# A change to a kernel

A Trainium2 kernel in Tile for eight cores. Each change is traced through the code before it is run; then its result is given, and at the end why.

## The inputs

From the reference program:

~~~python
kernel_name = 'mk_seq_postln_d1_jaxref_r8_5bcde5'
_drawn_inputs = setup_float32
def setup_float32(seed: int=0):
    np.random.seed(seed)
    _w = jnp.asarray
    def _L0_attn_setup():
        import jax, jax.numpy as jnp
        import numpy as np
        HEADS = 64
        DIM_HEAD = 64
        SCALE = DIM_HEAD ** (-0.5)
        EPS = 1e-06
        key = jax.random.key(0)
        ks = jax.random.split(key, 6)
        b, s, dim = (2, 512, 128)
        inner = HEADS * DIM_HEAD
        std = 0.02
        return {'x': jax.random.normal(ks[0], (b, s, dim), dtype=jnp.float32), 'Wq': jax.random.normal(ks[1], (dim, inner), dtype=jnp.float32) * std, 'Wk': jax.random.normal(ks[2], (dim, inner), dtype=jnp.float32) * std, 'Wv': jax.random.normal(ks[3], (dim, inner), dtype=jnp.float32) * std, 'Wo': jax.random.normal(ks[4], (inner, dim), dtype=jnp.float32) * std, 'bo': jnp.zeros((dim,), dtype=jnp.float32)}
    _L0_attn_in = _L0_attn_setup()
    def _L0_ffn_setup():
        import jax, jax.numpy as jnp
        import numpy as np
        BLOCK = 16
        _GRID = jnp.array([0.0, 0.5, 1.0, 1.5, 2.0, 3.0, 4.0, 6.0], dtype=jnp.float32)
        _MID = jnp.array([0.25, 0.75, 1.25, 1.75, 2.5, 3.5, 5.0], dtype=jnp.float32)
        def fp4_quant_dequant(x):
            shape = x.shape
            xb = x.reshape(shape[:-1] + (shape[-1] // BLOCK, BLOCK))
            scale = jnp.max(jnp.abs(xb), axis=-1, keepdims=True) / 6.0
            scale = jnp.maximum(scale, jnp.float32(1e-12))
            xn = xb / scale
            idx = jnp.searchsorted(_MID, jnp.abs(xn))
            q = _GRID[idx] * jnp.sign(xn) * scale
            return q.reshape(shape)
        def fp4_linear(x, w):
            xq = fp4_quant_dequant(x)
            wq = fp4_quant_dequant(w)
            return jnp.einsum('bsk,nk->bsn', xq, wq)
        key = jax.random.key(0)
        k1, k2, k3, k4 = jax.random.split(key, 4)
        H, I = (128, 352)
        x = jax.random.normal(k1, (4, 512, H), dtype=jnp.float32)
        w_gate = jax.random.normal(k2, (I, H), dtype=jnp.float32) * 0.02
        w_up = jax.random.normal(k3, (I, H), dtype=jnp.float32) * 0.02
        w_down = jax.random.normal(k4, (H, I), dtype=jnp.float32) * 0.02
        return {'x': x, 'w_gate': w_gate, 'w_up': w_up, 'w_down': w_down}
    _L0_ffn_in = _L0_ffn_setup()
    _d = {'L0_attn_x': _L0_attn_in['x'], 'L0_attn_Wq': _L0_attn_in['Wq'], 'L0_attn_Wk': _L0_attn_in['Wk'], 'L0_attn_Wv': _L0_attn_in['Wv'], 'L0_attn_Wo': _L0_attn_in['Wo'], 'L0_attn_bo': _L0_attn_in['bo'], 'L0_ffn_w_gate': _L0_ffn_in['w_gate'], 'L0_ffn_w_up': _L0_ffn_in['w_up'], 'L0_ffn_w_down': _L0_ffn_in['w_down']}
    _x0 = _d['L0_attn_x']
    _d['L0_attn_x'] = jax.random.normal(jax.random.fold_in(jax.random.key(0), 1), (32, 256, 128), dtype=_x0.dtype)
    del _x0
    return _d
def setup_float32(seed=0):
    import zlib
    import numpy as np
    out = dict(_drawn_inputs(seed))
    spreads = {'L0_attn_bo': (0.0, 0.1)}
    factors = {'L0_attn_Wk': 5.071, 'L0_ffn_w_gate': 5.777, 'L0_ffn_w_up': 5.683, 'L0_ffn_w_down': 5.703}
    for name, (base, spread) in spreads.items():
        noise = np.random.default_rng([zlib.crc32(name.encode()), seed]).standard_normal(out[name].shape)
        drawn = base * np.exp(spread * noise) if base else spread * noise
        out[name] = jnp.asarray(drawn.astype(out[name].dtype))
    for name, factor in factors.items():
        out[name] = (out[name] * factor).astype(out[name].dtype)
    return out
def setup_inputs():
    return {k: jnp.asarray(v).astype(jnp.bfloat16) for k, v in setup_float32(0).items()}
~~~

## The kernel

This version passes the check below.

~~~python
from contextlib import ExitStack
import concourse.bass as bass
from concourse import masks, mybir
dt = mybir.dt
ACT = mybir.ActivationFunctionType
ALU = mybir.AluOpType
AX = mybir.AxisListType
F32, BF, FH, I32 = dt.float32, dt.bfloat16, dt.float16, dt.int32
NCH = 4
H = 64
GROUPS = [7, 7, 7, 7, 6, 6, 6, 6, 6, 6]
def input_shard_spec():
    return {"L0_attn_x": (("core_a", "core_b", "hbm"), None, None)}
def kernel(tc, ins, outs):
    nc = tc.nc
    ins = {k: v[tuple([slice(None)] * len(v.shape))] for k, v in ins.items()}
    x = ins["L0_attn_x"].flatten_outer_dims()
    out = outs[0][:, :, :].flatten_outer_dims()
    with ExitStack() as st:
        cst = st.enter_context(tc.tile_pool(name="cst", bufs=1))
        big = st.enter_context(tc.tile_pool(name="big", bufs=2))
        wrk = st.enter_context(tc.tile_pool(name="wrk", bufs=2))
        ps = st.enter_context(tc.tile_pool(name="ps", bufs=1, space=bass.MemoryType.PSUM))
        xn = cst.tile([128, NCH, 2, 128], BF, name="xn")
        nc.sync.dma_start(out=xn[:], in_=x.rearrange("(c p u) d -> p c u d", p=128, u=2))
        W = {}
        for nm in ("Wk", "Wv", "Wq"):
            W[nm] = cst.tile([128, 4096], BF, name=nm)
            for s in range(4):
                nc.sync.dma_start(out=W[nm][:, s * 1024:(s + 1) * 1024], in_=ins["L0_attn_" + nm][:, s * 1024:(s + 1) * 1024])
        Wo2 = cst.tile([128, 64, 128], BF, name="Wo2")
        wo = ins["L0_attn_Wo"].rearrange("(i j) n -> i j n", i=64)
        nc.sync.dma_start(out=Wo2[0:64], in_=wo)
        nc.sync.dma_start(out=Wo2[64:128], in_=wo)
        wraw = cst.tile([128, 1120], BF, name="wraw")
        nc.gpsimd.memset(wraw[96:128, 256:384], 0.0)
        nc.gpsimd.memset(wraw[96:128, 640:768], 0.0)
        for k, nm in enumerate(("L0_ffn_w_gate", "L0_ffn_w_up")):
            v = wraw[:, k * 384:(k + 1) * 384].rearrange("p (t d) -> p t d", d=128)
            nc.scalar.dma_start(out=v[:, 0:2], in_=ins[nm][0:256, :].rearrange("(t p) d -> p t d", p=128))
            nc.scalar.dma_start(out=v[0:96, 2], in_=ins[nm][256:352, :])
        nc.scalar.dma_start(out=wraw[:, 768:1120], in_=ins["L0_ffn_w_down"][:, :])
        bo_b = cst.tile([128, 128], BF, name="bo_b")
        nc.scalar.dma_start(out=bo_b[:], in_=ins["L0_attn_bo"].unsqueeze(0).to_broadcast([128, 128]))
        ident = cst.tile([128, 128], BF, name="ident")
        masks.make_identity(nc, ident[:])
        identh = cst.tile([128, 128], FH, name="identh")
        nc.vector.tensor_copy(out=identh[:], in_=ident[:])
        ident64 = cst.tile([128, 128], FH, name="ident64")
        nc.vector.tensor_scalar(out=ident64[:], in0=ident[:], scalar1=1.0 / 64, scalar2=None, op0=ALU.mult)
        xb = cst.tile([128, NCH, 2, 128], F32, name="xb")
        nc.gpsimd.tensor_tensor(out=xb[:], in0=xn[:], in1=bo_b[:].unsqueeze(1).unsqueeze(1).to_broadcast([128, NCH, 2, 128]), op=ALU.add)
        nhalf = cst.tile([128, 2], F32, name="nhalf")
        nc.gpsimd.memset(nhalf[:], -0.5)
        xT = cst.tile([128, NCH, 2, 128], BF, name="xT")
        def xtrans():
            for c in range(NCH):
                tp = ps.tile([128, 2, 128], BF, name="tp", tag="pj", bufs=4)
                for u in range(2):
                    nc.tensor.transpose(tp[:, u], xn[:, c, u], ident[:])
                nc.scalar.copy(out=xT[:, c], in_=tp[:])
        def quant(src, n, outt, tag, eng):
            nb = n // 16
            s3 = src.rearrange("p (b k) -> p b k", k=16)
            am = wrk.tile([128, nb], F32, name="am" + tag)
            nc.vector.tensor_reduce(out=am[:], in_=s3, axis=AX.X, op=ALU.max, apply_absolute_value=True)
            sc = wrk.tile([128, nb], F32, name="sc" + tag)
            nc.vector.tensor_scalar(out=sc[:], in0=am[:], scalar1=(1.0 + 2.0 ** -22) / 6.0, scalar2=1e-12, op0=ALU.mult, op1=ALU.max)
            rc = wrk.tile([128, nb], F32, name="rc" + tag)
            nc.vector.reciprocal(out=rc[:], in_=sc[:])
            v = wrk.tile([128, n], F32, name="v" + tag, tag="qv", bufs=1)
            v3 = v[:].rearrange("p (b k) -> p b k", k=16)
            eng.tensor_tensor(out=v3, in0=s3, in1=rc[:].unsqueeze(2).to_broadcast([128, nb, 16]), op=ALU.mult)
            P = wrk.tile([128, n], I32, name="P" + tag, tag="qP", bufs=1)
            nc.vector.tensor_scalar(out=P[:], in0=v[:].bitcast(I32), scalar1=0x7F800000, scalar2=0x00400000, op0=ALU.bitwise_and, op1=ALU.bitwise_or)
            M = P[:].bitcast(F32)
            nc.vector.tensor_scalar(out=M, in0=M, scalar1=1.5, scalar2=2.0 ** 22, op0=ALU.max, op1=ALU.mult)
            nc.vector.tensor_tensor(out=v[:], in0=v[:], in1=M, op=ALU.add)
            nc.vector.tensor_tensor(out=v[:], in0=v[:], in1=M, op=ALU.subtract)
            b0 = 0
            for o in outt:
                b1 = b0 + o.shape[-1] // 16
                eng.tensor_tensor(out=o.rearrange("p (b k) -> p b k", k=16), in0=v3[:, b0:b1], in1=sc[:, b0:b1].unsqueeze(2).to_broadcast([128, b1 - b0, 16]), op=ALU.mult)
                b0 = b1
        WT = {}
        def weights():
            wq8 = cst.tile([128, 768], FH, name="wq8")
            wd8 = cst.tile([128, 352], BF, name="wd8")
            quant(wraw[:], 1120, [wq8[:], wd8[:]], "w", nc.gpsimd)
            WT["g"] = cst.tile([128, 384], FH, name="WgT")
            WT["u"] = cst.tile([128, 384], FH, name="WuT")
            WT["d"] = cst.tile([128, 3, 128], BF, name="WdT")
            for k, nm in enumerate("gu"):
                tp = ps.tile([128, 384], FH, name="tpw", tag="pj", bufs=4)
                for t in range(3):
                    nc.tensor.transpose(tp[:, t * 128:(t + 1) * 128], wq8[:, k * 384 + t * 128:k * 384 + (t + 1) * 128], identh[:])
                nc.scalar.copy(out=WT[nm][:], in_=tp[:])
            tp = ps.tile([128, 3, 128], BF, name="tpw", tag="pj", bufs=4)
            for t in range(3):
                m = 128 if t < 2 else 96
                nc.tensor.transpose(tp[:m, t], wd8[:, t * 128:t * 128 + m], ident[:])
            nc.scalar.copy(out=WT["d"][:, 0:2], in_=tp[:, 0:2])
            nc.scalar.copy(out=WT["d"][:96, 2], in_=tp[:96, 2])
        def proj(c, wname, h0):
            pj = ps.tile([128, 4, 128], F32, name="pj", tag="pj", bufs=4)
            for k in range(4):
                w = W[wname][:, (h0 + k) * 64:(h0 + k + 1) * 64]
                for s in range(2):
                    nc.tensor.matmul(pj[64 * s:64 * s + 64, k], lhsT=w, rhs=xT[:, c, :, 64 * s:64 * s + 64], start=True, stop=True)
            return pj
        def ln(z, o, eng_out):
            stt = wrk.tile([128, 2, 6], F32, name="bst")
            mv = wrk.tile([128, 2, 2], F32, name="mv")
            for u in range(2):
                nc.vector.bn_stats(out=stt[:, u], in_=z[:, u])
                nc.vector.bn_aggr(out=mv[:, u], in_=stt[:, u])
            rs = wrk.tile([128, 2], F32, name="rs")
            nc.gpsimd.tensor_scalar(out=rs[:], in0=mv[:, :, 1], scalar1=1e-5, scalar2=None, op0=ALU.add)
            nc.gpsimd.tensor_tensor(out=rs[:], in0=rs[:], in1=nhalf[:], op=ALU.pow)
            for u in range(2):
                nc.vector.tensor_scalar(out=o[:, u], in0=z[:, u], scalar1=mv[:, u, 0:1], scalar2=rs[:, u:u + 1], op0=ALU.subtract, op1=ALU.mult)
        ores = [cst.tile([128, 2, 128], BF, name=f"ores{c}") for c in range(NCH)]
        ST = {}
        KD = {c: set(range(0, 16, 2)) for c in range(NCH)}
        VD = {0: set(range(0, 16, 2)), 1: {5, 10}, 2: {5, 10}, 3: {5, 10}}
        ATT = [(0, 7), (7, 7), (14, 7), (21, 7), (28, 6), (34, 6), (40, 6), (46, 6), (52, 6), (58, 6)]
        def kunits(c):
            acc = wrk.tile([128, 4, 128], F32, name="acc")
            accb = wrk.tile([128, 9, 4, 128], FH, name="accb", bufs=1)
            ST["accb", c] = accb
            nd = na = 0
            tot = len(KD[c])
            for g in range(16):
                pj = proj(c, "Wk", g * 4)
                if g in KD[c]:
                    if nd == 0:
                        nc.vector.tensor_scalar(out=acc[:], in0=pj[:], scalar1=0.0, scalar2=None, op0=ALU.max)
                    else:
                        nc.vector.scalar_tensor_tensor(out=acc[:] if nd < tot - 1 else accb[:, 8], in0=pj[:], scalar=0.0, in1=acc[:], op0=ALU.max, op1=ALU.add)
                    nd += 1
                else:
                    nc.scalar.activation(out=accb[:, na], in_=pj[:], func=ACT.Relu)
                    na += 1
                yield
        def ksum(c):
            accb = ST["accb", c]
            kp = ps.tile([128, 128], F32, name="kp", tag="pj", bufs=4)
            n = 9 * 4
            for k in range(n):
                nc.tensor.matmul(kp[:], lhsT=ident64[:], rhs=accb[:, k // 4, k % 4], start=k == 0, stop=k == n - 1)
            nc.scalar.copy(out=ST["V", c][:, 64], in_=kp[:])
        def vunit(c, g):
            V = ST["V", c]
            pj = proj(c, "Wv", g * 4)
            vs = V[:, g * 4:(g + 1) * 4]
            if g in VD[c]:
                nc.vector.tensor_tensor(out=vs, in0=pj[:], in1=V[:, 64:65].to_broadcast([128, 4, 128]), op=ALU.mult)
            else:
                nc.scalar.copy(out=vs, in_=pj[:])
                nc.gpsimd.tensor_tensor(out=vs, in0=vs, in1=V[:, 64:65].to_broadcast([128, 4, 128]), op=ALU.mult)
        def qunit(c, g):
            pj = proj(c, "Wq", g * 4)
            nc.scalar.activation(out=ST["Q", c][:, g * 4:(g + 1) * 4], in_=pj[:], func=ACT.Relu)
        def vq(c):
            ST["V", c] = big.tile([128, 65, 128], FH, name="V")
            ST["Q", c] = big.tile([128, 64, 128], FH, name="Q")
            for g in range(4):
                qunit(c, g)
            yield
            ksum(c)
            for g in range(4):
                vunit(c, g)
            yield
            for b in range(6):
                vunit(c, 4 + 2 * b)
                vunit(c, 5 + 2 * b)
                qunit(c, 4 + 2 * b)
                qunit(c, 5 + 2 * b)
                yield
        def att(c):
            Q, V = ST["Q", c], ST["V", c]
            O = big.tile([128, 64, 2, 64], FH, name="O", bufs=1)
            ST["O", c] = O
            for gi, (s0, n) in enumerate(ATT):
                at = ps.tile([128, 2, 512], F32, name="at", tag="at", bufs=2)
                a4 = at[:, :, 0:455].rearrange("p r (n j) -> p r n j", j=65)
                for s in range(n):
                    for r in range(2):
                        for u in range(2):
                            tk = u * 64 + s0 + s
                            nc.tensor.matmul(a4[64 * u:64 * u + 64, r, s], lhsT=Q[64 * r:64 * r + 64, :, tk], rhs=V[64 * r:64 * r + 64, :, tk], start=True, stop=True)
                rc = wrk.tile([128, 2, 7], F32, name="nrm", bufs=4)
                nc.vector.tensor_scalar(out=rc[:, :, :n], in0=a4[:, :, :n, 64], scalar1=8e-6 / 64, scalar2=None, op0=ALU.add)
                nc.vector.reciprocal(out=rc[:, :, :n], in_=rc[:, :, :n])
                nc.vector.tensor_tensor(
                    out=O[:].rearrange("p j r s -> p r s j")[:, :, s0:s0 + n, :],
                    in0=a4[:, :, :n, 0:64],
                    in1=rc[:, :, :n].unsqueeze(3).to_broadcast([128, 2, n, 64]),
                    op=ALU.mult)
                if gi % 2 == 1:
                    yield
        def wo_part(c):
            y = ps.tile([128, 2, 512], F32, name="y", tag="at", bufs=2)
            ST["y", c] = y
            O = ST["O", c]
            for j in range(64):
                for u in range(2):
                    nc.tensor.matmul(y[:, u, 0:128], lhsT=O[64 * u:64 * u + 64, j].rearrange("p r s -> p (r s)"), rhs=Wo2[64 * u:64 * u + 64, j], start=j == 0, stop=j == 63)
                if j % 16 == 15:
                    yield
        def ffn(c):
            y = ST["y", c]
            z = wrk.tile([128, 2, 128], F32, name="z")
            nc.vector.tensor_tensor(out=z[:], in0=y[:, :, 0:128], in1=xb[:, c], op=ALU.add)
            x1 = wrk.tile([128, 2, 128], F32, name="x1")
            ln(z, x1, nc.vector)
            xq = wrk.tile([128, 256], FH, name="xq")
            quant(x1[:].rearrange("p u d -> p (u d)"), 256, [xq[:]], "x", nc.gpsimd)
            yield
            tp = ps.tile([128, 2, 128], FH, name="tpx", tag="pj", bufs=4)
            for u in range(2):
                nc.tensor.transpose(tp[:, u], xq[:, u * 128:(u + 1) * 128], identh[:])
            xqT = wrk.tile([128, 2, 128], FH, name="xqT")
            nc.scalar.copy(out=xqT[:], in_=tp[:])
            yield
            h = wrk.tile([128, 2, 352], F32, name="h", bufs=1)
            for u in range(2):
                gu = ps.tile([128, 2, 512], F32, name="gu", tag="at", bufs=2)
                nc.tensor.matmul(gu[:, 0, 0:352], lhsT=xqT[:, u], rhs=WT["g"][:, 0:352], start=True, stop=True)
                nc.tensor.matmul(gu[:, 1, 0:352], lhsT=xqT[:, u], rhs=WT["u"][:, 0:352], start=True, stop=True)
                sg = wrk.tile([128, 352], F32, name="sg")
                nc.scalar.activation(out=sg[:], in_=gu[:, 0, 0:352], func=ACT.Silu)
                nc.vector.tensor_tensor(out=h[:, u], in0=gu[:, 1, 0:352], in1=sg[:], op=ALU.mult)
            hq = wrk.tile([128, 2, 352], BF, name="hq", bufs=1)
            quant(h[:].rearrange("p u d -> p (u d)"), 704, [hq[:].rearrange("p u d -> p (u d)")], "h", nc.gpsimd)
            yield
            tp = ps.tile([128, 3, 2, 128], BF, name="tph", tag="pj", bufs=4)
            hqT = wrk.tile([128, 3, 2, 128], BF, name="hqT")
            for u in range(2):
                for t in range(3):
                    m = 128 if t < 2 else 96
                    nc.tensor.transpose(tp[:m, t, u], hq[:, u, t * 128:t * 128 + m], ident[:])
            nc.scalar.copy(out=hqT[:, 0:2], in_=tp[:, 0:2])
            nc.scalar.copy(out=hqT[:96, 2], in_=tp[:96, 2])
            yield
            dn = ps.tile([128, 2, 128], F32, name="dn", tag="pj", bufs=4)
            for u in range(2):
                for t in range(3):
                    m = 128 if t < 2 else 96
                    nc.tensor.matmul(dn[:, u], lhsT=hqT[:m, t, u], rhs=WT["d"][:m, t], start=t == 0, stop=t == 2)
            z2 = wrk.tile([128, 2, 128], F32, name="z2")
            nc.vector.tensor_tensor(out=z2[:], in0=dn[:], in1=x1[:], op=ALU.add)
            ln(z2, ores[c], nc.vector)
        def go(g, n=1):
            for _ in range(n):
                next(g, None)
        with tc.manual_schedule(engines={mybir.EngineType.PE}):
            xtrans()
            for p in range(NCH + 2):
                k = kunits(p) if p < NCH else iter(())
                w = wo_part(p - 2) if p >= 2 else iter(())
                v = vq(p) if p < NCH else iter(())
                a = att(p - 1) if 1 <= p <= NCH else iter(())
                for _ in range(4):
                    go(k, 4)
                    go(w)
                go(k, 9)
                go(w, 9)
                f = ffn(p - 2) if p >= 2 else iter(())
                go(f)
                go(v)
                go(v)
                if p == 0:
                    weights()
                go(f)
                go(a)
                go(v)
                go(f)
                go(a)
                go(v)
                go(v)
                go(a)
                go(v)
                go(f)
                go(a)
                go(v)
                go(f)
                go(a)
                go(v)
                for g in (v, a, f):
                    go(g, 20)
        every = [cst.tile([128, 8, 256], BF, name=f"every{c}") for c in range(NCH)]
        with tc.collective(replica_groups=[list(range(8))], shared_outs=[e[:] for e in every], sems=NCH) as cc:
            for c in range(NCH):
                cc.remote_dma_broadcast_einops(every[c][:], ores[c][:].rearrange("p u d -> p (u d)"), remote_sem=cc.sems[c], repeat="R p f -> S p R f")
            for c in range(NCH):
                cc.wait_inc(cc.sems[c], 16, acquire=[every[c][:]])
        ov = out.rearrange("(r c p u) d -> c p r (u d)", r=8, c=NCH, p=128)
        for c in range(NCH):
            (nc.sync if c % 2 else nc.scalar).dma_start(out=ov[c], in_=every[c][:])
~~~

## The check

Each version is built for the chip and then run in the instruction-level simulator with its race detector on. The run must end, and the outputs must be finite and agree with the reference within bounds. A version can fail by a data race, a semaphore race, a deadlock, NaN or inf, wrong values, a read of memory that it has not written, or a refusal by the build. The simulator fills memory that was never written with NaN and refuses most reads of bytes that still belong to an earlier tile. Tile gives a tile its slot at its first write; tiles of one tag take their slots in the order in which the code first writes them, while other ready work may be reordered; a deadlock over slots is found when the kernel is built.

## Change 1, to the kernel above

~~~diff
--- before.py
+++ after.py
@@ -23,6 +23,8 @@
         ps = st.enter_context(tc.tile_pool(name="ps", bufs=1, space=bass.MemoryType.PSUM))
         xn = cst.tile([128, NCH, 2, 128], BF, name="xn")
         nc.sync.dma_start(out=xn[:], in_=x.rearrange("(c p u) d -> p c u d", p=128, u=2))
+        bo_b = cst.tile([128, 128], BF, name="bo_b")
+        nc.scalar.dma_start(out=bo_b[:], in_=ins["L0_attn_bo"].unsqueeze(0).to_broadcast([128, 128]))
         W = {}
         for nm in ("Wk", "Wv", "Wq"):
             W[nm] = cst.tile([128, 4096], BF, name=nm)
@@ -37,11 +39,9 @@
         nc.gpsimd.memset(wraw[96:128, 640:768], 0.0)
         for k, nm in enumerate(("L0_ffn_w_gate", "L0_ffn_w_up")):
             v = wraw[:, k * 384:(k + 1) * 384].rearrange("p (t d) -> p t d", d=128)
-            nc.scalar.dma_start(out=v[:, 0:2], in_=ins[nm][0:256, :].rearrange("(t p) d -> p t d", p=128))
-            nc.scalar.dma_start(out=v[0:96, 2], in_=ins[nm][256:352, :])
-        nc.scalar.dma_start(out=wraw[:, 768:1120], in_=ins["L0_ffn_w_down"][:, :])
-        bo_b = cst.tile([128, 128], BF, name="bo_b")
-        nc.scalar.dma_start(out=bo_b[:], in_=ins["L0_attn_bo"].unsqueeze(0).to_broadcast([128, 128]))
+            nc.sync.dma_start(out=v[:, 0:2], in_=ins[nm][0:256, :].rearrange("(t p) d -> p t d", p=128))
+            nc.sync.dma_start(out=v[0:96, 2], in_=ins[nm][256:352, :])
+        nc.sync.dma_start(out=wraw[:, 768:1120], in_=ins["L0_ffn_w_down"][:, :])
         ident = cst.tile([128, 128], BF, name="ident")
         masks.make_identity(nc, ident[:])
         identh = cst.tile([128, 128], FH, name="identh")
@@ -71,12 +71,11 @@
             v = wrk.tile([128, n], F32, name="v" + tag, tag="qv", bufs=1)
             v3 = v[:].rearrange("p (b k) -> p b k", k=16)
             eng.tensor_tensor(out=v3, in0=s3, in1=rc[:].unsqueeze(2).to_broadcast([128, nb, 16]), op=ALU.mult)
-            P = wrk.tile([128, n], I32, name="P" + tag, tag="qP", bufs=1)
-            nc.vector.tensor_scalar(out=P[:], in0=v[:].bitcast(I32), scalar1=0x7F800000, scalar2=0x00400000, op0=ALU.bitwise_and, op1=ALU.bitwise_or)
-            M = P[:].bitcast(F32)
-            nc.vector.tensor_scalar(out=M, in0=M, scalar1=1.5, scalar2=2.0 ** 22, op0=ALU.max, op1=ALU.mult)
-            nc.vector.tensor_tensor(out=v[:], in0=v[:], in1=M, op=ALU.add)
-            nc.vector.tensor_tensor(out=v[:], in0=v[:], in1=M, op=ALU.subtract)
+            A = wrk.tile([128, n], F32, name="A" + tag, tag="qP", bufs=1)
+            nc.scalar.activation(out=A[:], in_=v[:], func=ACT.Abs, scale=2.0 ** 22 - 4.0)
+            t = wrk.tile([128, n], F32, name="t" + tag, tag="qt", bufs=1)
+            nc.vector.scalar_tensor_tensor(out=t[:], in0=A[:], scalar=1.5 * 2.0 ** 22, in1=v[:], op0=ALU.max, op1=ALU.subtract)
+            nc.vector.scalar_tensor_tensor(out=v[:], in0=A[:], scalar=1.5 * 2.0 ** 22, in1=t[:], op0=ALU.max, op1=ALU.subtract)
             b0 = 0
             for o in outt:
                 b1 = b0 + o.shape[-1] // 16
@@ -121,93 +120,81 @@
                 nc.vector.tensor_scalar(out=o[:, u], in0=z[:, u], scalar1=mv[:, u, 0:1], scalar2=rs[:, u:u + 1], op0=ALU.subtract, op1=ALU.mult)
         ores = [cst.tile([128, 2, 128], BF, name=f"ores{c}") for c in range(NCH)]
         ST = {}
-        KD = {c: set(range(0, 16, 2)) for c in range(NCH)}
-        VD = {0: set(range(0, 16, 2)), 1: {5, 10}, 2: {5, 10}, 3: {5, 10}}
+        KD = {0: set(range(0, 16, 2)), 1: set(range(0, 16, 2)), 2: {0, 3, 6, 9, 11, 13}, 3: {0, 3, 6, 9, 11, 13}}
+        VD = {0: set(range(0, 16, 2)), 1: {3, 8, 13}, 2: {5, 10}, 3: {2, 6, 10, 13, 15}}
+        QD = {0: set(), 1: set(), 2: set(), 3: set()}
         ATT = [(0, 7), (7, 7), (14, 7), (21, 7), (28, 6), (34, 6), (40, 6), (46, 6), (52, 6), (58, 6)]
-        def kunits(c):
-            acc = wrk.tile([128, 4, 128], F32, name="acc")
-            accb = wrk.tile([128, 9, 4, 128], FH, name="accb", bufs=1)
-            ST["accb", c] = accb
-            nd = na = 0
-            tot = len(KD[c])
-            for g in range(16):
-                pj = proj(c, "Wk", g * 4)
-                if g in KD[c]:
-                    if nd == 0:
-                        nc.vector.tensor_scalar(out=acc[:], in0=pj[:], scalar1=0.0, scalar2=None, op0=ALU.max)
-                    else:
-                        nc.vector.scalar_tensor_tensor(out=acc[:] if nd < tot - 1 else accb[:, 8], in0=pj[:], scalar=0.0, in1=acc[:], op0=ALU.max, op1=ALU.add)
-                    nd += 1
+        def kunit(c, g):
+            if g == 0:
+                ST["acc", c] = wrk.tile([128, 4, 128], F32, name="acc")
+                ST["accb", c] = wrk.tile([128, 11, 4, 128], FH, name="accb", bufs=1)
+            acc, accb = ST["acc", c], ST["accb", c]
+            kd = sorted(KD[c])
+            pj = proj(c, "Wk", g * 4)
+            if g in KD[c]:
+                if g == kd[0]:
+                    nc.vector.tensor_scalar(out=acc[:], in0=pj[:], scalar1=0.0, scalar2=None, op0=ALU.max)
                 else:
-                    nc.scalar.activation(out=accb[:, na], in_=pj[:], func=ACT.Relu)
-                    na += 1
-                yield
+                    nc.vector.scalar_tensor_tensor(out=acc[:] if g != kd[-1] else accb[:, 16 - len(kd)], in0=pj[:], scalar=0.0, in1=acc[:], op0=ALU.max, op1=ALU.add)
+            else:
+                nc.scalar.activation(out=accb[:, g - sum(k < g for k in kd)], in_=pj[:], func=ACT.Relu)
         def ksum(c):
             accb = ST["accb", c]
             kp = ps.tile([128, 128], F32, name="kp", tag="pj", bufs=4)
-            n = 9 * 4
+            n = (17 - len(KD[c])) * 4
             for k in range(n):
                 nc.tensor.matmul(kp[:], lhsT=ident64[:], rhs=accb[:, k // 4, k % 4], start=k == 0, stop=k == n - 1)
-            nc.scalar.copy(out=ST["V", c][:, 64], in_=kp[:])
+            ST["ks", c] = wrk.tile([128, 1, 128], FH, name="ks")
+            nc.scalar.copy(out=ST["ks", c][:, 0], in_=kp[:])
         def vunit(c, g):
+            ks = ST["ks", c]
+            if g == 0:
+                ST["V", c] = big.tile([128, 65, 128], FH, name="V")
+                nc.scalar.copy(out=ST["V", c][:, 64:65], in_=ks[:])
             V = ST["V", c]
             pj = proj(c, "Wv", g * 4)
             vs = V[:, g * 4:(g + 1) * 4]
             if g in VD[c]:
-                nc.vector.tensor_tensor(out=vs, in0=pj[:], in1=V[:, 64:65].to_broadcast([128, 4, 128]), op=ALU.mult)
+                nc.vector.tensor_tensor(out=vs, in0=pj[:], in1=ks[:].to_broadcast([128, 4, 128]), op=ALU.mult)
             else:
                 nc.scalar.copy(out=vs, in_=pj[:])
-                nc.gpsimd.tensor_tensor(out=vs, in0=vs, in1=V[:, 64:65].to_broadcast([128, 4, 128]), op=ALU.mult)
+                nc.gpsimd.tensor_tensor(out=vs, in0=vs, in1=ks[:].to_broadcast([128, 4, 128]), op=ALU.mult)
         def qunit(c, g):
+            if g == 0:
+                ST["Q", c] = big.tile([128, 64, 128], FH, name="Q")
             pj = proj(c, "Wq", g * 4)
-            nc.scalar.activation(out=ST["Q", c][:, g * 4:(g + 1) * 4], in_=pj[:], func=ACT.Relu)
-        def vq(c):
-            ST["V", c] = big.tile([128, 65, 128], FH, name="V")
-            ST["Q", c] = big.tile([128, 64, 128], FH, name="Q")
-            for g in range(4):
-                qunit(c, g)
-            yield
-            ksum(c)
-            for g in range(4):
-                vunit(c, g)
-            yield
-            for b in range(6):
-                vunit(c, 4 + 2 * b)
-                vunit(c, 5 + 2 * b)
-                qunit(c, 4 + 2 * b)
-                qunit(c, 5 + 2 * b)
-                yield
-        def att(c):
+            if g in QD[c]:
+                nc.vector.tensor_scalar(out=ST["Q", c][:, g * 4:(g + 1) * 4], in0=pj[:], scalar1=0.0, scalar2=None, op0=ALU.max)
+            else:
+                nc.scalar.activation(out=ST["Q", c][:, g * 4:(g + 1) * 4], in_=pj[:], func=ACT.Relu)
+        def att(c, gi):
+            s0, n = ATT[gi]
             Q, V = ST["Q", c], ST["V", c]
-            O = big.tile([128, 64, 2, 64], FH, name="O", bufs=1)
-            ST["O", c] = O
-            for gi, (s0, n) in enumerate(ATT):
-                at = ps.tile([128, 2, 512], F32, name="at", tag="at", bufs=2)
-                a4 = at[:, :, 0:455].rearrange("p r (n j) -> p r n j", j=65)
-                for s in range(n):
-                    for r in range(2):
-                        for u in range(2):
-                            tk = u * 64 + s0 + s
-                            nc.tensor.matmul(a4[64 * u:64 * u + 64, r, s], lhsT=Q[64 * r:64 * r + 64, :, tk], rhs=V[64 * r:64 * r + 64, :, tk], start=True, stop=True)
-                rc = wrk.tile([128, 2, 7], F32, name="nrm", bufs=4)
-                nc.vector.tensor_scalar(out=rc[:, :, :n], in0=a4[:, :, :n, 64], scalar1=8e-6 / 64, scalar2=None, op0=ALU.add)
-                nc.vector.reciprocal(out=rc[:, :, :n], in_=rc[:, :, :n])
-                nc.vector.tensor_tensor(
-                    out=O[:].rearrange("p j r s -> p r s j")[:, :, s0:s0 + n, :],
-                    in0=a4[:, :, :n, 0:64],
-                    in1=rc[:, :, :n].unsqueeze(3).to_broadcast([128, 2, n, 64]),
-                    op=ALU.mult)
-                if gi % 2 == 1:
-                    yield
-        def wo_part(c):
-            y = ps.tile([128, 2, 512], F32, name="y", tag="at", bufs=2)
-            ST["y", c] = y
+            if gi == 0:
+                ST["O", c] = big.tile([128, 64, 2, 64], FH, name="O", bufs=2)
             O = ST["O", c]
-            for j in range(64):
+            at = ps.tile([128, 2, 512], F32, name="at", tag="at", bufs=2)
+            a4 = at[:, :, 0:455].rearrange("p r (n j) -> p r n j", j=65)
+            for s in range(n):
+                for r in range(2):
+                    for u in range(2):
+                        tk = u * 64 + s0 + s
+                        nc.tensor.matmul(a4[64 * u:64 * u + 64, r, s], lhsT=Q[64 * r:64 * r + 64, :, tk], rhs=V[64 * r:64 * r + 64, :, tk], start=True, stop=True)
+            rc = wrk.tile([128, 2, 7], F32, name="nrm", bufs=4)
+            nc.vector.tensor_scalar(out=rc[:, :, :n], in0=a4[:, :, :n, 64], scalar1=8e-6 / 64, scalar2=None, op0=ALU.add)
+            nc.vector.reciprocal(out=rc[:, :, :n], in_=rc[:, :, :n])
+            nc.vector.tensor_tensor(
+                out=O[:].rearrange("p j r s -> p r s j")[:, :, s0:s0 + n, :],
+                in0=a4[:, :, :n, 0:64],
+                in1=rc[:, :, :n].unsqueeze(3).to_broadcast([128, 2, n, 64]),
+                op=ALU.mult)
+        def wo(c, b):
+            if b == 0:
+                ST["y", c] = ps.tile([128, 2, 512], F32, name="y", tag="at", bufs=2)
+            y, O = ST["y", c], ST["O", c]
+            for j in range(b * 8, b * 8 + 8):
                 for u in range(2):
                     nc.tensor.matmul(y[:, u, 0:128], lhsT=O[64 * u:64 * u + 64, j].rearrange("p r s -> p (r s)"), rhs=Wo2[64 * u:64 * u + 64, j], start=j == 0, stop=j == 63)
-                if j % 16 == 15:
-                    yield
         def ffn(c):
             y = ST["y", c]
             z = wrk.tile([128, 2, 128], F32, name="z")
@@ -251,44 +238,42 @@
             z2 = wrk.tile([128, 2, 128], F32, name="z2")
             nc.vector.tensor_tensor(out=z2[:], in0=dn[:], in1=x1[:], op=ALU.add)
             ln(z2, ores[c], nc.vector)
-        def go(g, n=1):
-            for _ in range(n):
-                next(g, None)
+        def merge(R, streams):
+            ev = []
+            for k, (a, b, steps) in enumerate(streams):
+                n = len(steps)
+                for i, f in enumerate(steps):
+                    pos = a + (b - a) * (i + 0.5) / n
+                    ev.append((int(pos * R), k, i, f))
+            for e in sorted(ev, key=lambda e: e[:3]):
+                e[3]()
+        def K(c):
+            return [lambda g=g: kunit(c, g) for g in range(16)]
+        def V(c):
+            return [lambda g=g: vunit(c, g) for g in range(16)]
+        def Q(c):
+            return [lambda g=g: qunit(c, g) for g in range(16)]
+        def A(c):
+            return [lambda g=g: att(c, g) for g in range(10)]
+        def Wo(c):
+            return [lambda b=b: wo(c, b) for b in range(8)]
+        def F(c, *at):
+            g = ffn(c)
+            return [(t, t, [lambda: next(g, None)]) for t in at]
         with tc.manual_schedule(engines={mybir.EngineType.PE}):
             xtrans()
-            for p in range(NCH + 2):
-                k = kunits(p) if p < NCH else iter(())
-                w = wo_part(p - 2) if p >= 2 else iter(())
-                v = vq(p) if p < NCH else iter(())
-                a = att(p - 1) if 1 <= p <= NCH else iter(())
-                for _ in range(4):
-                    go(k, 4)
-                    go(w)
-                go(k, 9)
-                go(w, 9)
-                f = ffn(p - 2) if p >= 2 else iter(())
-                go(f)
-                go(v)
-                go(v)
-                if p == 0:
-                    weights()
-                go(f)
-                go(a)
-                go(v)
-                go(f)
-                go(a)
-                go(v)
-                go(v)
-                go(a)
-                go(v)
-                go(f)
-                go(a)
-                go(v)
-                go(f)
-                go(a)
-                go(v)
-                for g in (v, a, f):
-                    go(g, 20)
+            for f in K(0):
+                f()
+            ksum(0)
+            merge(8, [(0, 0.45, K(1)), (0.2, 0.7, V(0)), (0.5, 1, Q(0)), (0.75, 0.75, [lambda: ksum(1)])])
+            merge(10, [(0.05, 1, A(0)), (0, 0.5, K(2)), (0, 0.85, V(1)), (0.15, 1, Q(1)), (0.7, 0.7, [lambda: ksum(2)]), (0.85, 0.85, [weights])])
+            merge(12, [(0.35, 1, A(1)), (0, 0.33, Wo(0)), (0, 0.4, K(3)), (0.05, 0.8, V(2)), (0.1, 1, Q(2)), (0.55, 0.55, [lambda: ksum(3)])] + F(0, 0.34, 0.6, 0.65, 0.9, 0.97))
+            merge(12, [(0.35, 1, A(2)), (0, 0.33, Wo(1)), (0, 0.7, V(3)), (0.05, 1, Q(3))] + F(1, 0.34, 0.6, 0.65, 0.9, 0.97))
+            merge(10, [(0.1, 1, A(3)), (0, 0.4, Wo(2))] + F(2, 0.45, 0.75, 0.8, 0.97, 0.98))
+            for f in Wo(3):
+                f()
+            for _ in ffn(3):
+                pass
         every = [cst.tile([128, 8, 256], BF, name=f"every{c}") for c in range(NCH)]
         with tc.collective(replica_groups=[list(range(8))], shared_outs=[e[:] for e in every], sems=NCH) as cc:
             for c in range(NCH):
~~~

### Trace

1. The hunks, in order.
 - Loads: `bo_b` moves ahead of the weights; the `wraw` loads go from `nc.scalar` to `nc.sync`.
 - `quant`: the `P`/`M` chain becomes an ACT `Abs` into `A` (tag `qP`) plus two `scalar_tensor_tensor` through a new `t` (tag `qt`, bufs=1).
 - `KD`, `VD`, `QD`: new sets. `accb` goes from 9 to 11 groups; the `ksum` count becomes `(17 - len(KD[c])) * 4`; new tile `ks` in `wrk`.
 - `kunit`, `att` and `wo` become plain functions; V, Q, O and y are made at g, gi or b equal to 0. `O` goes from bufs=1 to bufs=2.
 - The schedule becomes `merge` calls over streams.

2. Loads. `memset(wraw[96:128, 256:384])` and `[96:128, 640:768]` cover exactly the rows that the `v[0:96, 2]` loads omit. Every column 0..1119 still has a writer before `quant` reads it. `bo_b` is written under the same name before `xb` reads it. The Trainium skill's DMA page treats SP and ACT as HWDGE issuers, and these are plain copies. `wo` the access pattern is consumed by the two Wo2 loads before `def wo` rebinds it. Closed.

3. `quant` arithmetic: does it round onto the same grid? With B = max(|v|·(2^22−4), 1.5·2^22), t = B − v and result B − t.
 - |v| < 1.5: B = 6291456 and t lies in [2^22, 2^23), spacing 0.5, giving 0, 0.5, 1, 1.5.
 - 1.5 to 2: B is at most 2^23−8, so a negative v adds at most 2 and t stays below 2^23; spacing 0.5.
 - 2 to 4: B is at most 2^24−16; adding 4 stays below 2^24; spacing 1.
 - 4 to 6: spacing 2, giving 4 or 6.
 - Just above 2 or 4, a finer spacing still rounds to 2 or 4.
 B is itself a multiple of the spacing, so B − t is exact. Ties were pushed down by the unchanged `(1.0 + 2.0 ** -22) / 6.0`. Zero padding gives v = 0, B = 1.5·2^22, result 0.

4. Operands of `quant`. `Abs` reads fp32 SBUF and writes fp32 SBUF. The ScalarE page lists abs among the 1-ULP functions and in every table set. Both vector instructions take two full-partition fp32 inputs starting at partition 0, so the different-quadrant hang does not apply. The second writes `v` while reading `A` and `t`, with no overlap. Tags are written in the order qv, qP, qt in each call. Closed.

5. K accumulation. For c=2, KD = {0,3,6,9,11,13}, 6 entries. g=1 writes accb[1−1=0]; g=8 writes accb[8−3=5]; g=15 writes accb[15−6=9]. The last DVE group, g=13, writes accb[16−6=10]. The count is (17−6)·4 = 44, indices 0..10, all written. For c=0, 8 entries: g=15 writes accb[7], g=14 writes accb[8], 36 matmuls over 0..8. No unwritten group is read.

6. Order of producers and `ks`. K(0) and ksum(0) precede the first merge. In merge(8), K(1) ends near 0.45, ksum(1) is at bin 6, and V(0) uses `ks` 0. In merge(10), K(2) ends by bin 4, ksum(2) is at bin 7, and V(1) reads `ks` 1 while `ks` 2 takes the slot of `ks` 0, whose readers lie in the previous merge. In merge(12), K(3) ends before bin 6, where ksum(3) sits. `accb` with one buffer holds: each K(c+1) comes after ksum(c) in PE order.

7. V and Q slots. V(2) and Q(2) first write in the third merge; A(0), the reader of V(0) and Q(0), finished in the second. V(3) likewise follows A(1). A(c) always begins in the merge after V(c) and Q(c) complete. Column 64 of V is copied from `ks` at g=0. Closed.

8. PSUM tag `at`: could y and the attention tiles lock? In the first merge(12), Wo(0)'s last step is int(0.309·12)=3; A(1) gi 0 falls in bin 4, as does F's first segment, so y is complete on PE before any `at`. In the last merge, Wo(2) runs in bins 0..3 while A(3) gi 0, 1, 2 fall in bins 1, 2, 3. y holds one slot; the others need one slot in turn. Slots come from a free pool, and gi 0's readers are DVE instructions that do not need y, so its slot returns. Were slots strictly rotated, gi 1 would want y's slot before y's last matmul; the free pool closes this. Banks: pj 4×1 plus at 2×2 = 8, unchanged.

9. `ffn` has four yields, five segments; each F lists five times, and `for _ in ffn(3)` drains the last. `weights` runs in bin 8 of merge(10), before WT is read in the next merge. Closed.

10. SBUF space: does the growth fit? Bytes per partition, small tiles padded to 32.
 - cst: xn 2048, W 24576, Wo2 16384, wraw 2240, bo_b and three identities 1024, xb 4096, nhalf 32, xT 2048, wq8 1536, wd8 704, WgT, WuT and WdT 2304, ores 2048, every 16384. Total 75424.
 - big: V 2×16640 = 33280, Q 2×16384 = 32768, O 2×16384 = 32768. Total 98816.
 - wrk: am, sc, rc: w 6×288 = 1728, x 384, h 6×192 = 1152; qv, qP, qt 3×4480 = 13440; bst 128, mv 64, rs 64; acc 4096; accb 11264; nrm 256; z 2048; x1 2048; xq 1024; xqT 1024; h 2816; sg 2816; hq 1408; hqT 3072; z2 2048; ks 512. Total 51392.
 Sum 75424 + 98816 + 51392 = 225632.

11. Against the limit. The Trainium skill's SBUF page gives 224 KiB active less 16 KiB of DMA-descriptor scratch, about 208 KiB, 212992 bytes. The sum exceeds that by 12640. The same addition for the passing kernel removes O 16384, qt 4480, accb 2048 and ks 512, giving 202208, which fits with 10784 to spare. The growth of 23424 is more than twice the room. Could lifetimes share bytes across pools? All pools stay open in one `ExitStack` to the end, and each tag owns its bufs slots, so nothing printed lets them overlap. If the scratch were not reserved, 229376 would hold it with 3744 spare; that is the remaining route to a pass.

12. Weighing. The rounding, indices, producer order and slot order all close. The one fault is the space total, met at the build on every schedule: the second O buffer alone overruns the passing kernel's slack. The forecast is that the build refuses the kernel for lack of SBUF, with the doubt resting on whether the scratch is really subtracted.

Verdict before the run: the build refuses it (chance of passing: 24 in 100).

### Result

The version was refused by the build.

~~~text
ValueError: Not enough space for pool "wrk" with 50.1875 kb per partition, max_allocated=0 in MemoryType.SB. There was 37.6875 kb per partition left
Pool allocated at kernel.py:29
~~~

## Trying a fix

Steps 10 and 11 found it. Step 10's `wrk` total, 51392 bytes, is the message's 50.1875 kb; `cst` and `big` before it left 37.6875 kb, so it is 12.5 kb short. Undoing `bufs=2` on `O` alone frees 16 kb, but `A(3)` must then follow `Wo(2)`, as both `at` slots would otherwise lock.

~~~diff
--- before.py
+++ after.py
@@ -172,5 +172,5 @@
             Q, V = ST["Q", c], ST["V", c]
             if gi == 0:
-                ST["O", c] = big.tile([128, 64, 2, 64], FH, name="O", bufs=2)
+                ST["O", c] = big.tile([128, 64, 2, 64], FH, name="O", bufs=1)
             O = ST["O", c]
             at = ps.tile([128, 2, 512], F32, name="at", tag="at", bufs=2)
@@ -270,5 +270,5 @@
             merge(12, [(0.35, 1, A(1)), (0, 0.33, Wo(0)), (0, 0.4, K(3)), (0.05, 0.8, V(2)), (0.1, 1, Q(2)), (0.55, 0.55, [lambda: ksum(3)])] + F(0, 0.34, 0.6, 0.65, 0.9, 0.97))
             merge(12, [(0.35, 1, A(2)), (0, 0.33, Wo(1)), (0, 0.7, V(3)), (0.05, 1, Q(3))] + F(1, 0.34, 0.6, 0.65, 0.9, 0.97))
-            merge(10, [(0.1, 1, A(3)), (0, 0.4, Wo(2))] + F(2, 0.45, 0.75, 0.8, 0.97, 0.98))
+            merge(10, [(0.4, 1, A(3)), (0, 0.4, Wo(2))] + F(2, 0.45, 0.75, 0.8, 0.97, 0.98))
             for f in Wo(3):
                 f()
~~~

With one `O`, `wrk` has 53.6875 kb for its 50.1875 kb, 3.5 kb spare. The new risk is a lock over `O`. `Wo(0)` and `Wo(1)` end in bin 3 and `A(1)` and `A(2)` begin in bin 4; the patched `A(3)` also begins in bin 4, after `Wo(2)` ends in bin 3. Every reader of the old `O` thus precedes the next writer's matmuls. A numerical or slot fault hidden by the refusal remains the doubt. Chance of passing: 85 in 100.

The patched version passed the check.

The run confirms that the space suffices and that the order passes; the patched version was not run on a chip. It tested both lines together, so the predicted lock is not proven. "`A(3)` must then follow `Wo(2)`" is too strong: gi 0 could come earlier, and only gi 1 onward would lock. The patch cures the fault, giving up the second `O` buffer and the overlap of `A(3)` with `Wo(2)`. The 1120-column `quant` call is another place to save bytes.

## Why change 1 failed

The rule comes from the message: a pool whose tags together need more bytes per partition than the pools opened before it have left is refused. The pool named is the one that no longer fits, not necessarily the one that grew most: the added `O` buffer lies in `big` and takes its room from `wrk`. Before the change one `O` buffer, no `qt` tag and 9 groups in `accb` kept the total within the space.

On a chip. The build refuses this version, so no program exists and nothing reaches a chip.

The trace in hindsight. The forecast of the trace was right, and steps 10 and 11 decided it. Step 11 is 160 bytes off the real shortage in "The sum exceeds that by 12640": the message's two amounts differ by 12800. Its "10784 to spare" is likewise 10624, since 23424 − 12800 = 10624. The difference of 160 bytes lies outside `wrk` and has no printed line.

The result settles the open doubt over the scratch: the summed `cst` and `big`, 174240, plus the 38592 bytes left gives 212832, close to 212992 and far from 229376. The patched version showed no second fault.

To carry over. When a change adds a buffer or a scratch tag to a nearly full kernel, add up bufs × largest tile for each tag over all open pools and compare it with the usable 208 KiB. If a buffer is then taken back, check that the schedule does not rely on it.
